# A change to a kernel

A Trainium2 kernel in raw Bass. Each change is traced through the code before it is run; then its result is given, and at the end why.

## The inputs

The reference program's inputs, by name, type and shape:

~~~text
L0_attn_a_x: float32 [1, 1024, 512]
L0_attn_a_wq_a: float32 [128, 512]
L0_attn_a_q_a_ln_w: float32 [128]
L0_attn_a_wq_b: float32 [4096, 128]
L0_attn_a_wkv_a: float32 [96, 512]
L0_attn_a_kv_a_ln_w: float32 [32]
L0_attn_a_wkv_b: float32 [6144, 32]
L0_attn_a_wo: float32 [512, 4096]
L0_attn_b_W_in: float32 [2048, 512]
L0_attn_b_conv_w: float32 [1024, 4]
L0_attn_b_conv_b: float32 [1024]
L0_attn_b_W_x: float32 [64, 1024]
L0_attn_b_W_dt: float32 [1024, 32]
L0_attn_b_b_dt: float32 [1024]
L0_attn_b_A_log: float32 [1024, 16]
L0_attn_b_D: float32 [1024]
L0_attn_b_W_out: float32 [512, 1024]
L0_ffn_W_gate: float32 [1376, 512]
L0_ffn_W_up: float32 [1376, 512]
L0_ffn_W_down: float32 [512, 1376]
~~~

## The kernel

This version passes the check below. Parts that the changes do not touch are left out, as marked.

~~~python
import math
from contextlib import ExitStack
import numpy as np
import concourse.bass as bass
from concourse import mybir
F32 = mybir.dt.float32
F32R = mybir.dt.float32r
BF16 = mybir.dt.bfloat16
ALU = mybir.AluOpType
ACT = mybir.ActivationFunctionType
AX_X = mybir.AxisListType.X
P = 128
S, DM = 1024, 512
NT = S // P
DC = DM // P
H, NOPE, ROPE, VD = 32, 64, 64, 128
QR, KVR = 128, 32
HG = 4
NG = H // HG
QW = ROPE + KVR
QK = QW + 1
SOFTMAX_SCALE = (NOPE + ROPE) ** -0.5 * (0.1 * math.log(128.0) + 1.0) ** 2
# ... lines 23 to 47 left out
        self.sem, self.base = handle, base
    def __call__(self, value):
        return self.sem, self.base + value
def layer(nc, x, wq_a, q_ln, wq_b, wkv_a, kv_ln, wkv_b, wo, w_in, conv_w, conv_b, w_x, w_dt, b_dt,
          a_log, d_skip, w_out, w_gate, w_up, w_down, rope_cos, rope_sin, out):
    top = ExitStack()
    def sb_in(stack, name, shape, dt=F32):
        return stack.enter_context(nc.sbuf_tensor(name, shape, dt))
    def sem(name):
        return top.enter_context(nc.semaphore(name))
    with top:
        bank = [top.enter_context(nc.psum_tensor(f"bank{i}", [P, 512], F32)) for i in range(8)]
        X = sb_in(top, "X", [P, NT, DM])
        XnT = sb_in(top, "XnT", [P, DC, S])
        ident = sb_in(top, "ident", [P, P])
        identb = sb_in(top, "identb", [P, P], BF16)
        ones = sb_in(top, "ones", [P, KVR])
# ... lines 65 to 79 left out
        def layer_norm(tag, load=None):
# ... lines 81 to 86 left out
            with nc.Block() as block:
                @block.vector
                def _(dve):
# ... lines 90 to 97 left out
                    for t in range(NT):
                        dve.tensor_scalar(Xn[:, t, :], X[:, t, :], meanvar[:, t, 0:1], rstd[:, t:t + 1],
                                          ALU.subtract, ALU.mult).then_inc(xn_done.sem, 1)
                @block.gpsimd
                def _(pool):
                    if load is not None:
                        pool.memset(neghalf[:], -0.5).then_inc(const_step, 1)
                        pool.memset(ident[:], 0.0).then_inc(const_step, 1)
                        pool.memset(ones[:], 1.0).then_inc(consts, 1)
# ... lines 107 to 110 left out
                        pool.tensor_copy(identb[:], ident[:]).then_inc(consts, 1)
                    pool.wait_ge(*aggr_done(NT))
                    pool.tensor_scalar(veps[:, 0:NT], meanvar[:, :, 1], 1e-5, None, ALU.add).then_inc(eps_done.sem, 1)
# ... lines 114 to 116 left out
                def _(pe):
# ... lines 118 to 126 left out
                def _(act):
# ... lines 128 to 132 left out
                def _(sp):
# ... lines 134 to 137 left out
        WQ = sb_in(att, "WQ", [P, H * QW])
        WVO = sb_in(att, "WVO", [P, NG, DM])
        QnT = sb_in(att, "QnT", [P, S])
        KTM = sb_in(att, "KTM", [P, NT, QK])
        KTh = sb_in(att, "KTh", [QK, S], F32R)
        KTl = sb_in(att, "KTl", [QK, S], F32R)
        cosT = sb_in(att, "cosT", [P, NT, 2, 32])
        sinT = sb_in(att, "sinT", [P, NT, 2, 32])
        maskqk = sb_in(att, "maskqk", [P, P], BF16)
# ... lines 147 to 177 left out
        with nc.Block() as block:
            @block.sync
            def _(sp):
# ... lines 181 to 186 left out
                sp.dma_start(cosT[:], rope_cos.rearrange("(t p) (a i) -> p t a i", p=P, a=2)).then_inc(ld_small, 16)
                sp.dma_start(sinT[:], rope_sin.rearrange("(t p) (a i) -> p t a i", p=P, a=2)).then_inc(ld_small, 16)
                sp.dma_start(qlnw[:], q_ln.rearrange("(a r) -> a r", a=1).to_broadcast([P, QR])).then_inc(ld_small, 16)
                sp.dma_start(kvlnw[:], kv_ln.rearrange("(a r) -> a r", a=1).to_broadcast([P, KVR])).then_inc(ld_small, 16)
                wo_rows = wo.rearrange("(c p) k -> p c k", p=P)
                HW = H * VD // 2
                for half in range(2):
                    if half:
                        sp.wait_ge(wo_used, 1)
                    sp.dma_start(wo_nat[:], wo_rows[:, :, half * HW:(half + 1) * HW]).then_inc(ld_wo[half], 16)
            @block.gpsimd
            def _(pool):
                pool.memset(maskqk[:], 0.0).then_inc(masks0, 1)
# ... lines 200 to 205 left out
                pool.memset(KTM[:, :, QW:QK], 1.0).then_inc(ktm_done, 1)
                pool.wait_ge(ms_done, 2)
                pool.tensor_scalar(veps[:, 0:NT], ms[:, 0:NT], 1.0 / QR, 1e-6, ALU.mult, ALU.add).then_inc(rs_step, 1)
                pool.tensor_scalar(veps[:, NT:], ms[:, NT:], 1.0 / KVR, 1e-6, ALU.mult, ALU.add).then_inc(rs_step, 1)
# ... lines 210 to 212 left out
            def _(pe):
                pe.wait_ge(ld_a, 32)
                for c in range(DC):
# ... lines 216 to 218 left out
                    pe.transpose(bank[c % 2][:, QR:NQW], wkva_nat[:, c * P:(c + 1) * P],
                                 ident[0:KVR + ROPE, 0:KVR + ROPE]).then_inc(evac_in, 1)
# ... lines 221 to 239 left out
                for g in range(NG):
                    pe.wait_ge(ld_wo[g // 4], 16)
                    for j in range(HG):
# ... lines 243 to 245 left out
                        for c in range(DC):
                            last = pe.transpose(bank[4 + h % 2][:, c * P:(c + 1) * P],
                                                wo_nat[:, c, (h % 16) * VD:(h % 16 + 1) * VD], ident[:])
# ... lines 249 to 251 left out
                    pe.wait_ge(wot_done, HG * (g + 1))
                    if g >= 2:
                        pe.wait_ge(wvo_done, g - 1)
                    for j in range(HG):
                        last = pe.matmul(bank[6 + g % 2][32 * j:32 * j + 32, :], wv_nat[:, HG * g + j, :],
                                         woT[:, g % 2, j, :], start=True, stop=True)
                    last.then_inc(wvo_psum, 1)
                pe.wait_ge(evac_out, DC + NG)
                pe.wait_ge(qn_done, 1)
                for i in range(2):
                    for k in range(4):
                        last = pe.transpose(bank[i][:, k * P:(k + 1) * P], QAn[:, 4 * i + k, :], ident[:])
                    last.then_inc(evac_in, 1)
                pe.wait_ge(ktm_done, 3)
                pe.wait_ge(evac_out, DC + NG)
                for i in range(2):
                    for k in range(4):
                        last = pe.transpose(bank[2 + i][0:QK, k * P:(k + 1) * P], KTM[:, 4 * i + k, :], ident[:])
                    last.then_inc(kt_psum, 1)
            @block.scalar
            def _(act):
                for c in range(DC):
                    act.wait_ge(evac_in, c + 1)
                    act.copy(WaT[:, c, :], bank[c % 2][:, 0:NQW]).then_inc(evac_out, 1)
                for g in range(NG):
                    act.wait_ge(evac_in, DC + g + 1)
                    dst = WQ[:, g * HG * QW:(g + 1) * HG * QW].rearrange("p (j w) -> p j w", j=HG)
                    src = bank[g % 2][:, 0:HG * ROPE].rearrange("p (j w) -> p j w", j=HG)
                    for a in range(2):
                        act.copy(dst[:, :, 32 * a:32 * a + 32], src[:, :, a:ROPE:2])
                    act.copy(dst[:, :, ROPE:QW], bank[2 + g % 2][:, 0:HG * KVR].rearrange("p (j w) -> p j w", j=HG)).then_inc(evac_out, 1)
                for g in range(NG):
                    act.wait_ge(wvo_psum, g + 1)
                    act.copy(WVO[:, g, :], bank[6 + g % 2][:]).then_inc(wvo_done, 1)
                for i in range(2):
                    act.wait_ge(evac_in, DC + NG + i + 1)
                    act.copy(QnT[:, i * 512:(i + 1) * 512], bank[i][:]).then_inc(evac_out, 1)
                for i in range(2):
                    act.wait_ge(kt_psum, i + 1)
                    act.copy(KTh[:, i * 512:(i + 1) * 512], bank[2 + i][0:QK, :]).then_inc(kth_done, 1)
            @block.vector
            def _(dve):
# ... lines 294 to 297 left out
                dve.tensor_tensor(SQ[:], QA[:, :, 0:QR + KVR], QA[:, :, 0:QR + KVR], ALU.mult).then_inc(sq_done, 1)
                dve.wait_ge(sq_done, 1)
                dve.tensor_reduce(ms[:, 0:NT], SQ[:, :, 0:QR], AX_X, ALU.add).then_inc(ms_done, 1)
                dve.tensor_reduce(ms[:, NT:], SQ[:, :, QR:], AX_X, ALU.add).then_inc(ms_done, 1)
                dve.wait_ge(ld_small, 64)
                pairs = QA[:, :, QR + KVR:].rearrange("p t (i a) -> p t a i", a=2)
                for a in range(2):
                    dve.tensor_tensor(RAk[:, :, a, :], pairs[:, :, a, :], cosT[:, :, a, :], ALU.mult)
                    last = dve.tensor_tensor(RBk[:, :, a, :], pairs[:, :, 1 - a, :], sinT[:, :, a, :], ALU.mult)
                last.then_inc(kstep, 1)
                dve.wait_ge(kstep, 1)
                dve.tensor_tensor(KTM[:, :, 0:ROPE], RAk[:].rearrange("p t a i -> p t (a i)"),
                                  RBk[:].rearrange("p t a i -> p t (a i)"), ALU.add).then_inc(ktm_done, 1)
                dve.wait_ge(rs_done, 1)
                dve.tensor_tensor(SQ[:, :, 0:QR], QA[:, :, 0:QR], rs[:, 0:NT].unsqueeze(2).to_broadcast([P, NT, QR]),
                                  ALU.mult).then_inc(kstep, 1)
                dve.tensor_tensor(SQ[:, :, QR:], QA[:, :, QR:QR + KVR],
                                  rs[:, NT:].unsqueeze(2).to_broadcast([P, NT, KVR]), ALU.mult).then_inc(kstep, 1)
                dve.wait_ge(kstep, 3)
                dve.tensor_tensor(QAn[:], SQ[:, :, 0:QR], qlnw[:].unsqueeze(1).to_broadcast([P, NT, QR]),
                                  ALU.mult).then_inc(qn_done, 1)
                dve.tensor_tensor(KTM[:, :, ROPE:QW], SQ[:, :, QR:], kvlnw[:].unsqueeze(1).to_broadcast([P, NT, KVR]),
                                  ALU.mult).then_inc(ktm_done, 1)
                for h in range(H):
                    dve.wait_ge(wot_psum, h + 1)
                    if h >= 2 * HG:
                        dve.wait_ge(wvo_psum, h // HG - 1)
                    if h == 15:
                        dve.tensor_copy(woT[:, (h // HG) % 2, h % HG, :], bank[4 + h % 2][:]).then_inc(wot_done, 1)
                        dve.wait_ge(wot_done, 16)
                        dve.sem_inc(wo_used, 1)
                    else:
                        dve.tensor_copy(woT[:, (h // HG) % 2, h % HG, :], bank[4 + h % 2][:]).then_inc(wot_done, 1)
                for i in range(2):
                    dve.wait_ge(kth_done, i + 1)
                    dve.tensor_tensor(KTl[:, i * 512:(i + 1) * 512], bank[2 + i][0:QK, :],
                                      KTh[:, i * 512:(i + 1) * 512].bitcast(F32), ALU.subtract).then_inc(ktl_done, 1)
        core = ExitStack()
        OT = sb_in(core, "OT", [P, NG * S])
        QT = [(sb_in(core, f"QTh{i}", [QK, HG * P], F32R), sb_in(core, f"QTl{i}", [QK, HG * P], F32R)) for i in range(4)]
        Qtm = [sb_in(core, f"Qtm{i}", [P, HG, QW]) for i in range(2)]
        RA = [sb_in(core, f"RA{i}", [P, HG, 2, 32]) for i in range(2)]
# ... lines 340 to 573 stand in the diff
                @block.tensor
                def _(pe):
                    for i, t in enumerate(tiles):
                        if i >= 2:
                            pe.wait_ge(*added(i - 1))
                        for k in range(n):
                            last = pe.matmul(bank[i % 2][:], lhs(k, t), rhs(k), start=(k == 0), stop=(k == n - 1))
                        last.then_inc(psum_full.sem, 1)
                @block.vector
                def _(dve):
                    for i, t in enumerate(tiles):
                        dve.wait_ge(*psum_full(i + 1))
                        dve.tensor_tensor(X[:, t, :], bank[i % 2][:], X[:, t, :], ALU.add).then_inc(added.sem, 1)
        project_onto_x("attn", lambda g, t: OT[:, g * S + t * P:g * S + (t + 1) * P], lambda g: WVO[:, g, :], NG)
        def ffn(tag):
            layer_norm(tag)
            mem = ExitStack()
            WgT = sb_in(mem, f"WgT_{tag}", [P, DC, FF])
            WuT = sb_in(mem, f"WuT_{tag}", [P, DC, FF])
            WdT = sb_in(mem, f"WdT_{tag}", [P, FT, DM])
            nat = [sb_in(mem, f"nat{i}_{tag}", [P, FT * DM]) for i in range(2)]
            HT = sb_in(mem, f"HT_{tag}", [P, FT, CH])
            SG = [sb_in(mem, f"SG{i}_{tag}", [P, CH]) for i in range(2)]
            mem.close()
            ld = [again(f"ffn_ld{i}", 16 if i == 2 else 32) for i in range(3)]
            nat_free = again("nat_free", 1)
            tp, td = again("wt_psum", 3 * FT), again("wt_done", 3 * FT)
            gate_psum, up_psum, silu_done, h_done = (again(n, NCH * FT) for n in
                                                     ("gate_psum", "up_psum", "silu_done", "h_done"))
            down_psum, down_added = again("down_psum", NT), again("down_added", NT)
            rows = [min(P, FF - f * P) for f in range(FT)]
            FULL = FF // P
            with nc.Block() as block:
                @block.sync
                def _(sp):
                    for i, w in enumerate((w_gate, w_up)):
# ... lines 610 to 616 left out
                def _(pe):
                    i = 0
                    for m in range(2):
                        pe.wait_ge(*ld[m](32))
                        for f in range(FT):
# ... lines 622 to 624 left out
                            for c in range(DC):
                                last = pe.transpose(bank[i % 2][:, c * P:c * P + rows[f]],
                                                    v[0:rows[f], f, c * P:(c + 1) * P], ident[0:rows[f], 0:rows[f]])
# ... lines 628 to 631 left out
                    for f in range(FT):
                        pe.wait_ge(*td(i - 1))
                        for c in range(DC):
                            last = pe.transpose(bank[i % 2][0:rows[f], c * P:(c + 1) * P],
                                                v[:, c, f * P:f * P + rows[f]], ident[:])
# ... lines 637 to 660 left out
                def _(act):
                    for i in range(3 * FT):
                        m, f = divmod(i, FT)
                        act.wait_ge(*tp(i + 1))
                        if m < 2:
                            act.copy((WgT, WuT)[m][:, :, f * P:f * P + rows[f]],
                                     bank[i % 2][:].rearrange("p (c n) -> p c n", c=DC)[:, :, 0:rows[f]]).then_inc(td.sem, 1)
                        else:
                            act.copy(WdT[0:rows[f], f, :], bank[i % 2][0:rows[f], :]).then_inc(td.sem, 1)
                        if i == FT - 1:
                            act.wait_ge(*td(FT))
                            act.sem_inc(nat_free.sem, 1)
# ... lines 673 to 679 left out
                def _(dve):
                    for ch in range(NCH):
                        for f in range(FT):
# ... lines 683 to 687 left out
                            dve.tensor_tensor(HT[0:rows[f], f, :], bank[4 + n % 2][0:rows[f], :],
                                              SG[n % 2][0:rows[f], :], ALU.mult).then_inc(h_done.sem, 1)
                        for k in range(TPC):
                            t = ch * TPC + k
                            dve.wait_ge(*down_psum(t + 1))
                            dve.tensor_tensor(X[:, t, :], bank[6 + t % 2][:], X[:, t, :], ALU.add).then_inc(down_added.sem, 1)
# ... lines 694 to 725 left out
        with nc.Block() as block:
            @block.sync
            def _(sp):
                rows_in = w_in.rearrange("(q f p) d -> q p f d", p=P, q=4)
                for q in range(4):
# ... lines 731 to 733 left out
                    if q == 1:
# ... lines 735 to 739 left out
                        with nc.allow_non_contiguous_dma(reason="one value to a partition"):
                            for dst, src in ((convb, conv_b), (bdt, b_dt), (dsk, d_skip)):
                                sp.dma_start(dst[:], src.rearrange("(j p) -> p j", p=P)).then_inc(ld_v, 16)
            @block.tensor
            def _(pe):
# ... lines 745 to 786 left out
            def _(act):
                for i in range(16):
                    act.wait_ge(in_t, i + 1)
                    act.copy(WinT[:, :, i * P:(i + 1) * P], bank[i % 2][:].rearrange("p (c n) -> p c n", c=DC)).then_inc(in_e, 1)
                for j in range(DJ):
                    act.wait_ge(in_t, 17 + j)
                    act.copy(WoutT[:, j, :], bank[j % 2][:]).then_inc(in_e, 1)
                act.wait_ge(in_t, 25)
                act.copy(WxT[:].rearrange("p j w -> p (j w)"), bank[0][:]).then_inc(in_e, 1)
                for m in range(2):
                    act.wait_ge(in_t, 26 + m)
                    act.copy(WdtT[:, m * 512:(m + 1) * 512], bank[(1 + m) % 2][0:RK, :]).then_inc(in_e, 1)
                act.wait_ge(a_clamped, 1)
                act.activation(Aneg[:], Aneg[:], ACT.Exp).then_inc(a_step, 1)
# ... lines 801 to 807 left out
                for n in range(NCH * DJ):
# ... lines 809 to 813 left out
                    act.copy(XP[n % 2][:, KC - 1:], bank[2 + n % 2][:]).then_inc(xp_done, 1)
# ... lines 815 to 820 left out
            def _(pool):
# ... lines 822 to 835 left out
            def _(dve):
                dve.wait_ge(ld_v, 80)
                dve.tensor_scalar(Aneg[:], Aneg[:], A_LOG_MAX, None, ALU.min).then_inc(a_clamped, 1)
                for n in range(NCH * DJ):
# ... lines 840 to 845 left out
                    dve.tensor_scalar(a, XP[n % 2][:, KC - 1:], convw[:, j, KC - 1:KC], None, ALU.mult).then_inc(conv_step, 1)
                    for k in range(KC - 1):
                        dve.wait_ge(conv_step, 3 * n + k + 1)
                        dve.scalar_tensor_tensor(a, XP[n % 2][:, k:k + CH], convw[:, j, k:k + 1], a, ALU.mult,
                                                 ALU.add).then_inc(conv_done if k == KC - 2 else conv_step, 1)
        W3 = RK + 2 * NS
        for ch in range(NCH):
# ... lines 853 to 878 left out
            with nc.Block() as block:
                @block.tensor
                def _(pe):
# ... lines 882 to 897 left out
                def _(dve):
# ... lines 899 to 901 left out
                    dve.tensor_tensor(SSq[:], SS[:], SS[:], ALU.mult).then_inc(sx_step.sem, 1)
                    dve.wait_ge(*sx_step(2))
                    for i, (a, b) in enumerate(GROUPS):
                        dve.tensor_reduce(m3[:, i, :], SSq[:, :, a:b], AX_X, ALU.add).then_inc(sx_ms.sem, 1)
                    dve.wait_ge(*sx_r(1))
                    for i, (a, b) in enumerate(GROUPS):
                        dve.tensor_tensor(SSn[:, :, a:b], SS[:, :, a:b], r3[:, i, :].unsqueeze(2).to_broadcast([P, TPC, b - a]),
                                          ALU.mult).then_inc(sx_n.sem, 1)
                @block.gpsimd
                def _(pool):
# ... lines 912 to 919 left out
                def _(act):
# ... lines 921 to 930 left out
            with nc.Block() as block:
                @block.tensor
                def _(pe):
# ... lines 934 to 950 left out
                def _(act):
# ... lines 952 to 972 left out
                def _(pool):
# ... lines 974 to 981 left out
                def _(dve):
# ... lines 983 to 1035 left out
        with nc.Block() as block:
            @block.sync
            def _(sp):
# ... lines 1039 to 1055 left out
~~~

## The check

Each version is built for the chip and then run in the instruction-level simulator with its race detector on. The run must end, and the outputs must be finite and agree with the reference within bounds. A version can fail by a data race, a semaphore race, a deadlock, NaN or inf, wrong values, a read of memory that it has not written, or a refusal by the build. The simulator fills memory that was never written with NaN and refuses most reads of bytes that still belong to an earlier tile.

## Change 1, to the kernel above

~~~diff
--- before.py
+++ after.py
@@ -340,234 +340,296 @@
         RB = [sb_in(core, f"RB{i}", [P, HG, 2, 32]) for i in range(2)]
         mx = [sb_in(core, f"mx{i}", [P, HG, 2]) for i in range(2)]
         negm = [sb_in(core, f"negm{i}", [P, HG], BF16) for i in range(2)]
-        PT = [sb_in(core, f"PT{i}", [P, HG * P]) for i in range(4)]
+        NPT = 6
+        PT = [sb_in(core, f"PT{i}", [P, HG * P]) for i in range(NPT)]
+        PS = [sb_in(core, f"PS{i}", [P, HG * P]) for i in range(2)]
         rD = [sb_in(core, f"rD{i}", [P, P]) for i in range(2)]
         core.close()
         att.close()
-        q_psum, ra_done, lat_done, rope_done = sem("q_psum"), sem("ra_done"), sem("lat_done"), sem("rope_done")
+        q_psum, ra_done, rope_done = sem("q_psum"), sem("ra_done"), sem("rope_done")
         t_psum, qh_done, ql_done = sem("t_psum"), sem("qh_done"), sem("ql_done")
         p1_psum, p1_read, m_done, mrow_psum, mrow_done = (sem("p1_psum"), sem("p1_read"), sem("m_done"),
                                                           sem("mrow_psum"), sem("mrow_done"))
-        s_psum, p_done, pv_done, o_psum, rd_done, o_done = (sem("s_psum"), sem("p_done"), sem("pv_done"),
-                                                            sem("o_psum"), sem("rd_done"), sem("o_done"))
-        qlzero = sem("qlzero")
-        QB, TB, P1, ST, OD = 0, 1, (2, 3), (4, 5), (6, 7)
-        def unit(g, t):
-            return g * NT + t
-        def key_tile(g, t, k):
-            return g * (NT * (NT + 1) // 2) + (t * (t + 1) // 2 + k)
-        def max_chunks(t):
-            n = (t + 1) * P
-            if t == 0:
-                return [((0, 1), 0, n), ((2, 3), 0, n)]
-            if t == 1:
-                return [((0, 1), 0, n), ((2, 3), 0, n)]
-            return [((j,), a, min(n, a + 512) - a) for j in range(HG) for a in range(0, n, 512)]
-        CHUNKS = [len(max_chunks(t)) for t in range(NT)]
-        def chunk(g, t, i):
-            return g * sum(CHUNKS) + (sum(CHUNKS[:t]) + i)
-        def ahead(g, t, n):
-            return (g + (t + n) // NT, (t + n) % NT)
+        s_psum, p_done, pv_done, sum_done = sem("s_psum"), sem("p_done"), sem("pv_done"), sem("sum_done")
+        den_psum, rd_done, o_done, qlzero = sem("den_psum"), sem("rd_done"), sem("o_done"), sem("qlzero")
+        RING, TB, ST, OD = (0, 1), 2, (3, 4, 5), (6, 7)
+        ORDER = [7, 0, 6, 1, 5, 2, 4, 3]
+        UNITS, PAIR = NG * NT, NT + 1
+        STEPS = NT * (NT + 1) // 2
+        first_step = [sum(ORDER[i] + 1 for i in range(n)) for n in range(NT)]
+        def tile_of(n):
+            return ORDER[n % NT]
+        def unit_of(x):
+            i = max(i for i in range(NT) if first_step[i] <= x % STEPS)
+            return x // STEPS * NT + i, x % STEPS - first_step[i]
+        def step_of(n, k):
+            return n // NT * STEPS + first_step[n % NT] + k
+        def sums_through(x):
+            n, _ = unit_of(x)
+            return x + 1 - (n + 1)
+        def max_chunks(n):
+            keys = (tile_of(n) + 1) * P
+            if keys <= 256:
+                return [((0, 1), 0, keys), ((2, 3), 0, keys)]
+            return [((j,), a, min(keys, a + 512) - a) for j in range(HG) for a in range(0, keys, 512)]
+        CHUNKS = sum(len(max_chunks(i)) for i in range(NT))
+        def chunk_of(n, c):
+            return n // NT * CHUNKS + sum(len(max_chunks(i)) for i in range(n % NT)) + c
+        def side_work(x):
+            w, cur = x % PAIR, x // PAIR * 2
+            a1, b1, a2 = cur + 2, cur + 3, cur + 4
+            nb = len(max_chunks(b1))
+            todo = {0: [("project", b1, 0)], 1: [("transpose", a1, 0), ("maxrow", cur + 1, 0)],
+                    5: [("chunk", a1, 6), ("chunk", a1, 7), ("transpose", b1, 0)],
+                    6: [("maxrow", a1, 0)] + [("chunk", b1, c) for c in range(nb // 2)],
+                    7: [("chunk", b1, c) for c in range(nb // 2, nb)], 8: [("project", a2, 0)]}.get(w, [])
+            if 2 <= w <= 4:
+                todo = [("chunk", a1, 2 * w - 4), ("chunk", a1, 2 * w - 3)]
+            if x >= 1 and unit_of(x)[1] == 0:
+                todo = [("denominator", unit_of(x)[0] - 1, 0)] + todo
+            return [e for e in todo if e[1] < UNITS]
+        PROLOGUE = ([("project", 0, 0), ("project", 1, 0), ("transpose", 0, 0)] + [("chunk", 0, c) for c in range(8)]
+                    + [("transpose", 1, 0)] + [("chunk", 1, c) for c in range(2)] + [("maxrow", 0, 0), ("project", 2, 0)])
+        ring = [e for e in PROLOGUE if e[0] in ("project", "chunk")]
+        for x in range(UNITS // NT * STEPS):
+            ring += [e for e in side_work(x) if e[0] in ("project", "chunk")]
+        place = {e: i for i, e in enumerate(ring)}
+        def groups(eng, prologue, step, epilogue=None):
+            prologue()
+            for x in range(STEPS):
+                step(x, lambda v, per: v)
+            with eng.Fori(1, NG - 1) as g:
+                for x in range(STEPS, 2 * STEPS):
+                    step(x, lambda v, per: g * per + (v - per))
+            for x in range((NG - 1) * STEPS, NG * STEPS):
+                step(x, lambda v, per: v)
+            if epilogue is not None:
+                epilogue()
         with nc.Block() as block:
             @block.tensor
             def _(pe):
-                def project(g, t):
-                    if not (isinstance(g, int) and unit(g, t) < 1):
-                        pe.wait_ge(lat_done, unit(g, t))
-                    pe.matmul(bank[QB][:, 0:HG * QW], QnT[:, t * P:(t + 1) * P],
-                              WQ[:, bass.ds(g * (HG * QW), HG * QW)], start=True, stop=True).then_inc(q_psum, 1)
-                def transpose_q(g, t):
-                    pe.wait_ge(rope_done, unit(g, t) + 1)
-                    pe.wait_ge(lat_done, unit(g, t) + 1)
-                    if not (isinstance(g, int) and unit(g, t) < 1):
-                        pe.wait_ge(ql_done, unit(g, t))
+                def ring_bank(e, at):
+                    i = place[e]
+                    if i >= 2:
+                        kind, n, c = ring[i - 2]
+                        if kind == "project":
+                            pe.wait_ge(ra_done, at(n + 1, NT))
+                        else:
+                            pe.wait_ge(p1_read, at(chunk_of(n, c) + 1, CHUNKS))
+                    return bank[RING[i % 2]]
+                def project(n, at):
+                    t = tile_of(n)
+                    b = ring_bank(("project", n, 0), at)
+                    pe.matmul(b[:, 0:HG * QW], QnT[:, t * P:(t + 1) * P],
+                              WQ[:, bass.ds(at(n // NT, 1) * (HG * QW), HG * QW)], start=True, stop=True).then_inc(q_psum, 1)
+                def transpose(n, at):
+                    pe.wait_ge(rope_done, at(n + 1, NT))
+                    if n >= 1:
+                        pe.wait_ge(ql_done, at(n, NT))
                     for j in range(HG):
-                        last = pe.transpose(bank[TB][0:QW, j * P:(j + 1) * P], Qtm[t % 2][:, j, :], ident[:])
+                        last = pe.transpose(bank[TB][0:QW, j * P:(j + 1) * P], Qtm[n % 2][:, j, :], ident[:])
                     last.then_inc(t_psum, 1)
-                def pass_one(g, t):
-                    qh = QT[t % 4][0]
-                    pe.wait_ge(qh_done, unit(g, t) + 1)
-                    for i, (heads, a, n) in enumerate(max_chunks(t)):
-                        b = bank[P1[i % 2]]
-                        if not (isinstance(g, int) and chunk(g, t, i) < 2):
-                            pe.wait_ge(p1_read, chunk(g, t, i) - 1)
-                        for s, j in enumerate(heads):
-                            diag = a + n == (t + 1) * P
-                            last = pe.matmul(b[:, s * n:(s + 1) * n], qh[0:QW, j * P:(j + 1) * P], KTh[0:QW, a:a + n],
-                                             start=(s == 0), stop=not diag, skip_group_check=True)
-                            if diag:
-                                last = pe.matmul(b[:, (s + 1) * n - P:(s + 1) * n], identb[:], maskqk[:],
-                                                 start=False, stop=True, skip_group_check=True)
-                        last.then_inc(p1_psum, 1)
-                def max_row(g, t):
-                    pe.wait_ge(m_done, unit(g, t) + 1)
-                    if not (isinstance(g, int) and unit(g, t) < 1):
-                        pe.wait_ge(mrow_done, unit(g, t))
+                def chunk(n, c, at):
+                    qh = QT[n % 4][0]
+                    heads, a, m = max_chunks(n)[c]
+                    b = ring_bank(("chunk", n, c), at)
+                    pe.wait_ge(qh_done, at(n + 1, NT))
+                    diag = a + m == (tile_of(n) + 1) * P
+                    for i, j in enumerate(heads):
+                        last = pe.matmul(b[:, i * m:(i + 1) * m], qh[0:QW, j * P:(j + 1) * P], KTh[0:QW, a:a + m],
+                                         start=(i == 0), stop=not diag, skip_group_check=True)
+                    if diag:
+                        for i in range(len(heads)):
+                            last = pe.matmul(b[:, (i + 1) * m - P:(i + 1) * m], identb[:], maskqk[:],
+                                             start=False, stop=True, skip_group_check=True)
+                    last.then_inc(p1_psum, 1)
+                def max_row(n, at):
+                    pe.wait_ge(m_done, at(n + 1, NT))
+                    if n >= 1:
+                        pe.wait_ge(mrow_done, at(n, NT))
                     for j in range(HG):
-                        last = pe.matmul(bank[TB][QW:QK, j * P:(j + 1) * P], negm[t % 2][:, j:j + 1], identb[:],
+                        last = pe.matmul(bank[TB][QW:QK, j * P:(j + 1) * P], negm[n % 2][:, j:j + 1], identb[:],
                                          start=True, stop=True)
                     last.then_inc(mrow_psum, 1)
-                def scores(g, t, k):
-                    n = key_tile(g, t, k)
-                    b = bank[ST[(t * (t + 1) // 2 + k) % 2]]
-                    pe.wait_ge(p_done, n + 1)
-                    qh, ql = QT[t % 4]
+                def scores(x, at):
+                    n, k = unit_of(x)
+                    b = bank[ST[x % 3]]
+                    if x >= 3:
+                        pe.wait_ge(p_done, at(x - 2, STEPS))
+                    if k == 0:
+                        pe.wait_ge(mrow_done, at(n + 1, NT))
+                        pe.wait_ge(ql_done, at(n + 1, NT))
+                    qh, ql = QT[n % 4]
                     kt = slice(k * P, (k + 1) * P)
+                    diag = k == tile_of(n)
                     pe.matmul(b[:], KTh[:, kt], qh[:], start=True, stop=False)
                     pe.matmul(b[:], KTh[:, kt], ql[:], start=False, stop=False)
-                    last = pe.matmul(b[:], KTl[:, kt], qh[:], start=False, stop=(k != t))
-                    if k == t:
+                    last = pe.matmul(b[:], KTl[:, kt], qh[:], start=False, stop=not diag)
+                    if diag:
                         last = pe.matmul(b[:].rearrange("p (j n) -> p j n", j=HG), identb[:],
                                          maskkq[:].unsqueeze(1).to_broadcast([P, HG, P]), start=False, stop=True)
                     last.then_inc(s_psum, 1)
-                def values(g, t, k):
-                    n = key_tile(g, t, k)
-                    od, pt = bank[OD[t % 2]], PT[(t * (t + 1) // 2 + k) % 4]
-                    pe.wait_ge(p_done, n + 3)
+                def values(x, at):
+                    n, k = unit_of(x)
+                    pe.wait_ge(p_done, at(x + 1, STEPS))
+                    if k == 0 and n >= 2:
+                        pe.wait_ge(o_done, at(n - 1, NT))
                     for j in range(HG):
-                        pe.matmul(od[32 * j:32 * j + 32, 0:P], KTM[:, k, ROPE:QW], pt[:, j * P:(j + 1) * P],
-                                  start=(k == 0), stop=(k == t), skip_group_check=True)
+                        last = pe.matmul(bank[OD[n % 2]][32 * j:32 * j + 32, 0:P], KTM[:, k, ROPE:QW],
+                                         PT[x % NPT][:, j * P:(j + 1) * P], start=(k == 0), stop=(k == tile_of(n)),
+                                         skip_group_check=True)
+                    last.then_inc(pv_done, 1)
+                def denominator(n, at):
+                    t = tile_of(n)
+                    last_step = step_of(n, t)
+                    if t:
+                        pe.wait_ge(sum_done, at(sums_through(last_step), STEPS - NT))
+                    src = PS[n % 2] if t else PT[last_step % NPT]
                     for j in range(HG):
-                        last = pe.matmul(od[32 * j:32 * j + 32, P:2 * P], ones[:], pt[:, j * P:(j + 1) * P],
-                                         start=False, stop=(k == t), skip_group_check=True)
-                    last.then_inc(pv_done, 1)
-                    return last
-                def step(g, t, last_group):
-                    g2, t2 = ahead(g, t, 2)
-                    g1, t1 = ahead(g, t, 1)
-                    has2 = not (last_group and t + 2 >= NT)
-                    has1 = not (last_group and t + 1 >= NT)
-                    if has2:
-                        project(g2, t2)
-                    pe.wait_ge(mrow_done, unit(g, t) + 1)
-                    pe.wait_ge(ql_done, unit(g, t) + 1)
-                    pe.wait_ge(o_done, unit(g, t) + 1)
-                    half = (t + 1) // 2
-                    for k in range(t + 2):
-                        if k == half:
-                            if has1:
-                                max_row(g1, t1)
-                            if has2:
-                                transpose_q(g2, t2)
-                        if k <= t:
-                            scores(g, t, k)
-                        if k >= 1:
-                            values(g, t, k - 1)
-                    if has2:
-                        pass_one(g2, t2)
-                pe.sem_inc(p_done, 2)
-                pe.sem_inc(pv_done, 4)
-                pe.sem_inc(o_done, 2)
-                pe.wait_ge(qlzero, 4)
-                for t in range(2):
-                    project(0, t)
-                    transpose_q(0, t)
-                    pass_one(0, t)
-                max_row(0, 0)
-                with pe.Fori(0, NG - 1) as g:
-                    for t in range(NT):
-                        step(g, t, False)
-                for t in range(NT):
-                    step(NG - 1, t, True)
+                        last = pe.matmul(bank[OD[n % 2]][32 * j:32 * j + 32, P:2 * P], ones[:], src[:, j * P:(j + 1) * P],
+                                         start=False, stop=True, skip_group_check=True)
+                    last.then_inc(den_psum, 1)
+                def side(kind, n, c, at):
+                    if kind == "project":
+                        project(n, at)
+                    elif kind == "transpose":
+                        transpose(n, at)
+                    elif kind == "chunk":
+                        chunk(n, c, at)
+                    elif kind == "maxrow":
+                        max_row(n, at)
+                    else:
+                        denominator(n, at)
+                def prologue():
+                    pe.wait_ge(qlzero, 4)
+                    for e in PROLOGUE:
+                        side(*e, lambda v, per: v)
+                    for x in range(2):
+                        scores(x, lambda v, per: v)
+                def step(x, at):
+                    if x + 2 < NG * STEPS:
+                        scores(x + 2, at)
+                    for e in side_work(x):
+                        side(*e, at)
+                    values(x, at)
+                groups(pe, prologue, step, lambda: denominator(UNITS - 1, lambda v, per: v))
             @block.vector
             def _(dve):
-                def rope(g, t):
-                    q = bank[QB][:, 0:HG * QW].rearrange("p (j w) -> p j w", j=HG)
+                def rope(n, at):
+                    t = tile_of(n)
+                    q = bank[RING[place[("project", n, 0)] % 2]][:, 0:HG * QW].rearrange("p (j w) -> p j w", j=HG)
                     rot = q[:, :, 0:ROPE].rearrange("p j (a i) -> p j a i", a=2)
-                    dve.wait_ge(q_psum, unit(g, t) + 1)
-                    if not (isinstance(g, int) and unit(g, t) < 2):
-                        dve.wait_ge(rope_done, unit(g, t) - 1)
-                        dve.wait_ge(t_psum, unit(g, t) - 1)
-                    dve.tensor_tensor(RA[t % 2][:], rot, cosT[:, t].unsqueeze(1).to_broadcast([P, HG, 2, 32]), ALU.mult)
-                    dve.tensor_tensor(RB[t % 2][:], rot[:, :, ::-1, :],
+                    dve.wait_ge(q_psum, at(n + 1, NT))
+                    if n >= 2:
+                        dve.wait_ge(rope_done, at(n - 1, NT))
+                        dve.wait_ge(t_psum, at(n - 1, NT))
+                    dve.tensor_copy(Qtm[n % 2][:, :, ROPE:QW], q[:, :, ROPE:QW])
+                    dve.tensor_tensor(RA[n % 2][:], rot, cosT[:, t].unsqueeze(1).to_broadcast([P, HG, 2, 32]), ALU.mult)
+                    dve.tensor_tensor(RB[n % 2][:], rot[:, :, ::-1, :],
                                       sinT[:, t].unsqueeze(1).to_broadcast([P, HG, 2, 32]), ALU.mult).then_inc(ra_done, 1)
-                    dve.tensor_copy(Qtm[t % 2][:, :, ROPE:QW], q[:, :, ROPE:QW]).then_inc(lat_done, 1)
-                def low_part(g, t):
-                    qh, ql = QT[t % 4]
-                    dve.wait_ge(qh_done, unit(g, t) + 1)
+                def low_part(n, at):
+                    qh, ql = QT[n % 4]
+                    dve.wait_ge(qh_done, at(n + 1, NT))
                     dve.tensor_tensor(ql[0:QW, :], bank[TB][0:QW, :], qh[0:QW, :].bitcast(F32),
                                       ALU.subtract).then_inc(ql_done, 1)
-                def maxima(g, t):
-                    m = mx[t % 2]
-                    parts = -(-(t + 1) * P // 512)
-                    for i, (heads, a, n) in enumerate(max_chunks(t)):
-                        dve.wait_ge(p1_psum, chunk(g, t, i) + 1)
-                        dve.tensor_reduce(m[:, heads[0]:heads[-1] + 1, a // 512:a // 512 + 1],
-                                          bank[P1[i % 2]][:, 0:len(heads) * n].rearrange("p (s n) -> p s n", n=n),
-                                          AX_X, ALU.max).then_inc(p1_read, 1)
-                    dve.wait_ge(p1_read, chunk(g, t, CHUNKS[t]))
-                    if not (isinstance(g, int) and unit(g, t) < 2):
-                        dve.wait_ge(mrow_psum, unit(g, t) - 1)
-                    dve.tensor_reduce(negm[t % 2][:], m[:, :, 0:parts], AX_X, ALU.max, negate=True).then_inc(m_done, 1)
-                def normalize(g, t):
-                    od = bank[OD[t % 2]]
-                    dve.wait_ge(pv_done, key_tile(g, t, t) + 5)
-                    dve.reciprocal(rD[t % 2][:], od[:, P:2 * P]).then_inc(rd_done, 1)
-                    dve.wait_ge(rd_done, unit(g, t) + 1)
-                    dve.tensor_tensor(OT[:, bass.ds(g * S + t * P, P)], od[:, 0:P], rD[t % 2][:],
+                def maxima(n, c, at):
+                    m, chunks = mx[n % 2], max_chunks(n)
+                    heads, a, w = chunks[c]
+                    dve.wait_ge(p1_psum, at(chunk_of(n, c) + 1, CHUNKS))
+                    dve.tensor_reduce(m[:, heads[0]:heads[-1] + 1, a // 512:a // 512 + 1],
+                                      bank[RING[place[("chunk", n, c)] % 2]][:, 0:len(heads) * w].rearrange(
+                                          "p (s n) -> p s n", n=w), AX_X, ALU.max).then_inc(p1_read, 1)
+                    if c == len(chunks) - 1:
+                        dve.wait_ge(p1_read, at(chunk_of(n, c) + 1, CHUNKS))
+                        if n >= 2:
+                            dve.wait_ge(mrow_psum, at(n - 1, NT))
+                        dve.tensor_reduce(negm[n % 2][:], m[:, :, 0:a // 512 + 1], AX_X, ALU.max,
+                                          negate=True).then_inc(m_done, 1)
+                def normalize(n, at):
+                    od, t = bank[OD[n % 2]], tile_of(n)
+                    dve.wait_ge(den_psum, at(n + 1, NT))
+                    dve.reciprocal(rD[n % 2][:], od[:, P:2 * P]).then_inc(rd_done, 1)
+                    dve.wait_ge(rd_done, at(n + 1, NT))
+                    dve.tensor_tensor(OT[:, bass.ds(at(n // NT, 1) * S + t * P, P)], od[:, 0:P], rD[n % 2][:],
                                       ALU.mult).then_inc(o_done, 1)
-                def step(g, t, last_group):
-                    if not (last_group and t + 2 >= NT):
-                        rope(*ahead(g, t, 2))
-                        low_part(*ahead(g, t, 2))
-                    normalize(g, t)
-                    if not (last_group and t + 2 >= NT):
-                        maxima(*ahead(g, t, 2))
-                for i in range(4):
-                    dve.memset(QT[i][1][:].bitcast(F32), 0.0).then_inc(qlzero, 1)
-                dve.wait_ge(qlzero, 4)
-                for t in range(2):
-                    rope(0, t)
-                    low_part(0, t)
-                    maxima(0, t)
-                with dve.Fori(0, NG - 1) as g:
-                    for t in range(NT):
-                        step(g, t, False)
-                for t in range(NT):
-                    step(NG - 1, t, True)
+                def side(kind, n, c, at):
+                    if kind == "project":
+                        rope(n, at)
+                    elif kind == "transpose":
+                        low_part(n, at)
+                    elif kind == "chunk":
+                        maxima(n, c, at)
+                    elif kind == "denominator":
+                        normalize(n, at)
+                def prologue():
+                    for i in range(4):
+                        dve.memset(QT[i][1][:].bitcast(F32), 0.0).then_inc(qlzero, 1)
+                    dve.wait_ge(qlzero, 4)
+                    for e in PROLOGUE:
+                        side(*e, lambda v, per: v)
+                def step(x, at):
+                    for e in side_work(x):
+                        side(*e, at)
+                groups(dve, prologue, step, lambda: normalize(UNITS - 1, lambda v, per: v))
             @block.gpsimd
             def _(pool):
-                def rope_sum(g, t):
-                    pool.wait_ge(ra_done, unit(g, t) + 1)
-                    pool.tensor_tensor(Qtm[t % 2][:, :, 0:ROPE], RA[t % 2][:].rearrange("p j a i -> p j (a i)"),
-                                       RB[t % 2][:].rearrange("p j a i -> p j (a i)"), ALU.add).then_inc(rope_done, 1)
-                for t in range(2):
-                    rope_sum(0, t)
-                with pool.Fori(0, NG - 1) as g:
-                    for t in range(NT):
-                        rope_sum(*ahead(g, t, 2))
-                for t in range(NT - 2):
-                    rope_sum(*ahead(NG - 1, t, 2))
+                def rope_sum(n, at):
+                    pool.wait_ge(ra_done, at(n + 1, NT))
+                    pool.tensor_tensor(Qtm[n % 2][:, :, 0:ROPE], RA[n % 2][:].rearrange("p j a i -> p j (a i)"),
+                                       RB[n % 2][:].rearrange("p j a i -> p j (a i)"), ALU.add).then_inc(rope_done, 1)
+                def prologue():
+                    for kind, n, _ in PROLOGUE:
+                        if kind == "project":
+                            rope_sum(n, lambda v, per: v)
+                def step(x, at):
+                    for kind, n, _ in side_work(x):
+                        if kind == "project":
+                            rope_sum(n, at)
+                    n, k = unit_of(x)
+                    if k == 0:
+                        return
+                    pool.wait_ge(p_done, at(x + 1, STEPS))
+                    if k == 1 and n >= 2:
+                        pool.wait_ge(den_psum, at(n - 1, NT))
+                    if k >= 2:
+                        pool.wait_ge(sum_done, at(sums_through(x - 1), STEPS - NT))
+                    pool.tensor_tensor(PS[n % 2][:], PT[(x - 1) % NPT][:] if k == 1 else PS[n % 2][:], PT[x % NPT][:],
+                                       ALU.add).then_inc(sum_done, 1)
+                groups(pool, prologue, step)
             @block.scalar
             def _(act):
-                def high_part(g, t):
-                    act.wait_ge(t_psum, unit(g, t) + 1)
-                    act.copy(QT[t % 4][0][0:QW, :], bank[TB][0:QW, :]).then_inc(qh_done, 1)
-                def copy_max_row(g, t):
-                    act.wait_ge(mrow_psum, unit(g, t) + 1)
-                    act.copy(QT[t % 4][0][QW:QK, :], bank[TB][QW:QK, :]).then_inc(mrow_done, 1)
-                def probabilities(g, t, k):
-                    n, i = key_tile(g, t, k), t * (t + 1) // 2 + k
-                    act.wait_ge(s_psum, n + 1)
-                    act.wait_ge(pv_done, n + 1)
-                    act.activation(PT[i % 4][:], bank[ST[i % 2]][:], ACT.Exp, scale=SOFTMAX_SCALE).then_inc(p_done, 1)
-                def step(g, t, last_group):
-                    half = (t + 1) // 2
-                    for k in range(t + 1):
-                        if k == half:
-                            if not (last_group and t + 1 >= NT):
-                                copy_max_row(*ahead(g, t, 1))
-                            if not (last_group and t + 2 >= NT):
-                                high_part(*ahead(g, t, 2))
-                        probabilities(g, t, k)
-                for t in range(2):
-                    high_part(0, t)
-                copy_max_row(0, 0)
-                with act.Fori(0, NG - 1) as g:
-                    for t in range(NT):
-                        step(g, t, False)
-                for t in range(NT):
-                    step(NG - 1, t, True)
+                def high_part(n, at):
+                    act.wait_ge(t_psum, at(n + 1, NT))
+                    act.copy(QT[n % 4][0][0:QW, :], bank[TB][0:QW, :]).then_inc(qh_done, 1)
+                def copy_max_row(n, at):
+                    act.wait_ge(mrow_psum, at(n + 1, NT))
+                    act.copy(QT[n % 4][0][QW:QK, :], bank[TB][QW:QK, :]).then_inc(mrow_done, 1)
+                def probabilities(x, at):
+                    act.wait_ge(s_psum, at(x + 1, STEPS))
+                    if x >= NPT:
+                        n, k = unit_of(x - NPT)
+                        act.wait_ge(pv_done, at(x - NPT + 1, STEPS))
+                        y = x - NPT + 1 if unit_of(x - NPT + 1)[1] == 1 else x - NPT
+                        act.wait_ge(sum_done, at(sums_through(y), STEPS - NT))
+                        if tile_of(n) == 0:
+                            act.wait_ge(den_psum, at(n + 1, NT))
+                    act.activation(PT[x % NPT][:], bank[ST[x % 3]][:], ACT.Exp, scale=SOFTMAX_SCALE).then_inc(p_done, 1)
+                def side(kind, n, at):
+                    if kind == "transpose":
+                        high_part(n, at)
+                    elif kind == "maxrow":
+                        copy_max_row(n, at)
+                def prologue():
+                    for kind, n, _ in PROLOGUE:
+                        side(kind, n, lambda v, per: v)
+                    for x in range(2):
+                        probabilities(x, lambda v, per: v)
+                def step(x, at):
+                    if x + 2 < NG * STEPS:
+                        probabilities(x + 2, at)
+                    for kind, n, _ in side_work(x):
+                        side(kind, n, at)
+                groups(act, prologue, step)
         def project_onto_x(tag, lhs, rhs, n, tiles=range(NT)):
             psum_full, added = again("psum_full", len(tiles)), again("added", len(tiles))
             with nc.Block() as block:
~~~

### Trace

1. The hunk, part by part.
 - Buffers: PT grows from 4 to 6 slots and PS (2 slots) is new.
 - Semaphores: lat_done and o_psum go; sum_done and den_psum arrive; the initial sem_inc credits on p_done, pv_done and o_done go.
 - Banks: RING 0,1 (projections and max chunks together), TB 2, ST 3,4,5, OD 6,7.
 - Order: tiles run 7,0,6,1,5,2,4,3, as a flat sequence of 36 steps per group, with side_work filling steps.
 - Loop: group 0 is unrolled, Fori covers 1..6, group 7 is unrolled.
 - PE: scores two steps ahead, one denominator matmul set per unit.
 - DVE: the latent copy moves before the rope products.
 - Pool: accumulates PT into PS. ACT: new waits before Exp.

2. Space. PT adds 4 KiB and PS adds 4 KiB per partition. The visible core set is about 72 KiB, the visible att set about 48 KiB, X and XnT 32 KiB. That is near 153 KiB against about 208 KiB usable; lines 65 to 79 and 147 to 177 are left out, so the total cannot be formed. The visible margin is wide.

3. Does the loop formula match? `g * per + (v - per)` with g=1 gives v. It needs periodicity.
 - Chunks per tile 7..0: 8,8,8,8,4,4,2,2, total 44, so a group adds 44+8=52 ring entries, an even number, and bank parity repeats.
 - 36 is divisible by 6 (PT), 3 (ST) and 9 (PAIR); 8 by 4 (QT) and 2.
 - sums_through(x) = x - n; adding 36 to x adds 8 to n, hence 28 = STEPS - NT.
 - Some constants are negative (at(n-1) for n=8 gives g*8-1). Their values remain positive for g≥1.
 - The old loop's Fori(0, NG-1) was followed by explicit group NG-1, so the end is exclusive; the new split covers 0, 1..6, 7.

4. Order of side work against counters. Prologue: project 0,1; transpose 0; chunks 0; transpose 1; chunks 1; maxrow 0; project 2. x=0: project 3. x=1: transpose 2, maxrow 1. x=2..5: unit 2's chunks 0..7, and transpose 3 at x=5. x=6: maxrow 2 and chunk (3,0); x=7: chunk (3,1); x=8: project 4. x=9: denominator 1, project 5. Each kind is issued in ascending unit order, so cumulative waits name the intended event. Units a1 always have 8 chunks, matching the fixed 6 and 7 at w=5.

5. Ring reuse. Entry 2 (chunk 0,0) waits ra_done ≥ 1; entry 4 waits p1_read ≥ 1; entry 12 (project 2) waits p1_read ≥ 9, which is chunk (1,0), entry 10. Entry 14 (chunk 2,0) waits ra_done ≥ 3. Does ra_done cover the latent copy and RA? Only the RB product increments it, but it is the last of three on DVE, whose queue is strict FIFO as the Trainium skill's PSUM page says, and the pipeline flush of the VectorE page keeps a successor from finishing before its predecessor. The increment sits on the RB product itself and fires at its completion. Pool waits ra_done, then rope_done passes the fact on to the PE transpose, so removing lat_done loses nothing.
   Qtm reuse: rope(n) waits t_psum ≥ n-1, which is transpose n-2, before the moved copy.

6. TB bank. transpose(n) waits ql_done ≥ n, and low_part follows qh_done, so both readers have left. max_row(n) waits mrow_done ≥ n. Can PE write row 96 while DVE or ACT reads rows 0..95? Yes: at w=1 transpose a1 is followed by maxrow cur+1. Partition 96 is quadrant 3; rows 0..95 are quadrants 0..2. The Trainium skill's PSUM page states that different quadrants of one bank may be accessed at once, and that start clears only written quadrants. This closes.

7. QT slots. high_part(n) overwrites unit n-4's slot after t_psum n+1. For n=cur+2 that unit is cur-2, whose scores were issued in the previous pair; matmuls complete in program order, so t_psum covers them. For b1 the unit is cur-1, finished likewise: its last score is issued at w=7 of the previous pair.

8. Scores and values. scores(x) waits p_done ≥ x-2, that is Exp x-3, the same ST bank. Unit 1 at pair 0 starts at x=8, its scores issued at x=6, after maxrow 1 at x=1. In pair 3 unit 7 starts at w=5, scores at w=3, after w=1. Unit a1 scores are issued at w=7, after maxrow a1 at w=6. values(x) waits p_done ≥ x+1, and at k=0 o_done ≥ n-1, the previous user of that OD bank.

9. Denominator. Could it add to stale sums? values at k=0 uses start=True per quadrant 32j, clearing the whole bank's bits there; later values touch columns 0..127 only. The denominator with start=False finds columns 128..255 clear and overwrites. It is issued once per unit, so the result is the sum. PS[n%2] is complete: sum_done through the last step is awaited. For tile 0 the source is PT[last_step % 6], already awaited by values on the same queue.

10. PT and PS overwrites. Exp x=6 waits pv_done ≥ 1 and, since step 1 has k=1, sum_done ≥ 1: the sum that reads PT[0] and PT[1]. x=7 has y=1: sum_done ≥ 1, correct. For the tile-0 unit (step 8, n=1) Exp 14 waits den_psum ≥ 2, the denominator's read. Step 9 (k=0 of unit 2): Exp 15 sees unit_of(10) with k=1, so y=10, sums 10-2=8, correct. Pool's k=1 write to PS waits den_psum ≥ n-1, the read of unit n-2; k≥2 waits its own prior sum. Pool touches SBUF only.

11. Deadlock? PE and DVE walk the same side list. ACT's Exp(x+2) at step x needs pv_done through x-4, sums at most through x-3, and at worst the denominator issued at x-3. Pool's sum x-3 needs Exp x-3, from ACT step x-5. The denominator at x needs sum x-1, hence Exp x-1, from ACT step x-3; its scores were issued at PE step x-3. Pool's rope_sum at w=0 needs DVE rope, after normalize, whose denominator PE issues before project. max_row a1 at w=6 needs m_done from chunk 7 at w=5. No cycle appears.

12. Maxima. The final reduction waits its own p1_read, and reads `0:a // 512 + 1`: 1 part for keys ≤ 512, 2 above, matching what was written. negm reuse waits mrow_psum ≥ n-1. Two-head chunks write at most 512 columns; the mask matmuls moved after both heads, and add onto set bits without a new start.

13. Ends. The filter e[1] < UNITS drops projections past 63; scores stop at 288 steps; the epilogue does denominator and normalize for unit 63, giving o_done 64. OT is written once per group and tile.

14. Weighing. No fault followed from the printed lines. The riskiest new access is ACT's overwrite of PT slots now read by Pool as well as PE; it closes on `act.wait_ge(sum_done, at(sums_through(y), STEPS - NT))` with the pv_done and den_psum waits. The remaining doubt is unseen allocation and builder behaviour. The forecast is a pass.

Verdict before the run: it passes the check (chance of passing: 86 in 100).

### Result

The version passed the check.

## Why change 1 passed

A near version deadlocked:

~~~text
DeadlockException: Deadlock detected!
simulate(): machine quiescent with 43 timeline(s) still parked — deadlock:
  core 0 I-1023: parked on SemWait { wait: SyncWait { sync_type: semaphore, id: 154, ant_name: Some("o_done"), wait_mode: sem_ge_imm, wait_value: Some(1), wait_reg: None }, receive_overhead_ns: 29 }
  core 0 I-3126: parked on SemWait { wait: SyncWait { sync_type: semaphore, id: 152, ant_name: Some("den_psum"), wait_mode: sem_ge_imm, wait_value: Some(1), wait_reg: None }, receive_overhead_ns: 7 }
[cut]
~~~

From that version to this one:

~~~diff
--- before.py
+++ after.py
@@ -386,6 +386,6 @@
             if 2 <= w <= 4:
                 todo = [("chunk", a1, 2 * w - 4), ("chunk", a1, 2 * w - 3)]
-            if x >= 2 and (x - 1 == NG * STEPS or unit_of(x - 2)[1] == tile_of(unit_of(x - 2)[0])):
-                todo = [("denominator", unit_of(x - 2)[0], 0)] + todo
+            if x >= 1 and unit_of(x)[1] == 0:
+                todo = [("denominator", unit_of(x)[0] - 1, 0)] + todo
             return [e for e in todo if e[1] < UNITS]
         PROLOGUE = ([("project", 0, 0), ("project", 1, 0), ("transpose", 0, 0)] + [("chunk", 0, c) for c in range(8)]
@@ -510,7 +510,7 @@
                     if x + 2 < NG * STEPS:
                         scores(x + 2, at)
-                    values(x, at)
                     for e in side_work(x):
                         side(*e, at)
+                    values(x, at)
                 groups(pe, prologue, step, lambda: denominator(UNITS - 1, lambda v, per: v))
             @block.vector
~~~

The likeliest place to break was the reuse of the two OD banks. `values` for unit 2 starts at step 9, because unit 0 (tile 7) takes steps 0 to 7 and unit 1 (tile 0) only step 8. There `if k == 0 and n >= 2:` leads to `pe.wait_ge(o_done, at(n - 1, NT))`, which is o_done ≥ 1. That needs `normalize(0)`, which waits for den_psum ≥ 1, raised by `denominator(0)`.

The near version listed `denominator(0)` two steps after unit 0's last step, so at step 9, and PE issued `values(x, at)` before the side work. PE therefore waited for o_done ahead of the instruction that lets DVE raise it. The message shows the waits directly: I-1023 on o_done ≥ 1 and I-3126 on den_psum ≥ 1.

Now `if x >= 1 and unit_of(x)[1] == 0:` puts `denominator(0)` at step 8, before step 9's wait. Side work also precedes `values` within a step. Either edit alone would remove this cycle; neither was run alone.

The deciding rule comes from the code: on one in-order queue, the instruction that lets a wait be met must not stand behind that wait. The one-step tile-0 unit makes the spacing tight.

On a chip. No chip run of this version is shown, and a pass in the simulator leaves that open.

The trace in hindsight. The forecast was right. Step 4 ("x=9: denominator 1") came nearest, but it omitted `denominator(0)` at x=8. Step 8 named the o_done wait, yet step 11's "No cycle appears" never tested that edge, and step 14 ranked PT reuse first.

Step 7 is false: "its last score is issued at w=7 of the previous pair". That score belongs to w=8 and is issued two steps ahead, at w=6. The same step's "whose scores were issued in the previous pair" is also inexact, since the first two scores of unit cur-2 are issued before that pair begins. The conclusion stands.

Step 5 rests on a claim that its page does not support: the "pipeline flush" that "keeps a successor from finishing before its predecessor". The Trainium skill's VectorE page calls it a start-to-start gap, not a data-visibility fence, and says an instruction not held starts earlier.

Step 2 could not form the space total because of left-out lines; the pass settles that doubt for the build.

To carry over. When a kernel's units vary in length and a delayed finishing operation frees an accumulator bank, place that operation and the bank's next wait on one engine's queue for the shortest unit, and check that the operation is issued before the wait.
